# A change to a kernel

A Trainium2 kernel in Tile for eight cores. Each change is traced through the code before it is run; then its result is given, and at the end why.

## The inputs

From the reference program:

~~~python
kernel_name = 'mk_rec_standalone_d1_rec_r8_928428'
~~~

The reference program's inputs, by name, type and shape, before any split over the cores:

~~~text
r_strength: bfloat16 [512, 4, 4]
r_x: bfloat16 [512, 256]
L0_rec_er_W1: bfloat16 [256, 256]
L0_rec_er_b1: bfloat16 [256]
L0_rec_er_g1: bfloat16 [256]
L0_rec_er_be1: bfloat16 [256]
L0_rec_er_W2: bfloat16 [2048, 256]
L0_rec_er_b2: bfloat16 [2048]
L0_rec_ei_W1: bfloat16 [256, 256]
L0_rec_ei_b1: bfloat16 [256]
L0_rec_ei_g1: bfloat16 [256]
L0_rec_ei_be1: bfloat16 [256]
L0_rec_ei_W2: bfloat16 [2048, 256]
L0_rec_ei_b2: bfloat16 [2048]
L0_rec_Wq_r: bfloat16 [512, 512]
L0_rec_bq_r: bfloat16 [512]
L0_rec_Wq_i: bfloat16 [512, 512]
L0_rec_bq_i: bfloat16 [512]
L0_rec_Wk_r: bfloat16 [512, 512]
L0_rec_bk_r: bfloat16 [512]
L0_rec_Wk_i: bfloat16 [512, 512]
L0_rec_bk_i: bfloat16 [512]
L0_rec_Wv_r: bfloat16 [512, 512]
L0_rec_bv_r: bfloat16 [512]
L0_rec_Wv_i: bfloat16 [512, 512]
L0_rec_bv_i: bfloat16 [512]
L0_rec_Wo_r: bfloat16 [512, 512]
L0_rec_bo_r: bfloat16 [512]
L0_rec_Wo_i: bfloat16 [512, 512]
L0_rec_bo_i: bfloat16 [512]
L0_rec_int_Wr: bfloat16 [4, 512, 512]
L0_rec_int_Wi: bfloat16 [4, 512, 512]
L0_rec_meas_Mr: bfloat16 [512, 512]
L0_rec_meas_Mi: bfloat16 [512, 512]
L0_rec_post_W: bfloat16 [512, 512]
L0_rec_post_b: bfloat16 [512]
L0_rec_post_g: bfloat16 [512]
L0_rec_post_be: bfloat16 [512]
~~~

## The kernel

This version passes the check below.

~~~python
import numpy as np
import ml_dtypes
from concourse import mybir
AF = mybir.ActivationFunctionType
OP = mybir.AluOpType
AX = mybir.AxisListType
ET = mybir.EngineType
BF = mybir.dt.bfloat16
F32 = mybir.dt.float32
ALL = ("core_a", "core_b", "hbm")
P = "L0_rec_"
TINY = 2.0 ** -60
LNEXP = "natural_log_exp_and_others"
def input_shard_spec():
    return {"r_x": (ALL, None), "r_strength": (ALL, None, None)}
def _ap(t):
    return t[tuple(slice(None) for _ in t.shape)]
def _consts():
    c = np.zeros((128, 432), np.float32)
    p = np.arange(128)
    c[p, p] = 1.0
    for m in range(64):
        c[m + 64, 128 + m] = 1.0
        c[m, 128 + 64 + m] = -1.0
    c[p, 256 + p % 32] = 1.0
    c[p, 288 + p % 8] = 1.0
    c[p, 296 + p % 64] = 1.0
    c[p, 360 + p % 64] = -1.0
    c[:, 424:432] = np.where(p[:, None] % 8 == np.arange(8)[None], 0.0, -1e30)
    return c.astype(ml_dtypes.bfloat16)
def kernel(tc, ins, outs):
    with tc.manual_schedule(engines={ET.PE, ET.Activation, ET.DVE, ET.SP, ET.Pool}):
        _body(tc, ins, outs)
SEGS = ((0, 2, 256), (1, 4, 128), (3, 4, 128))
QS = ((0, 0, slice(0, 256, 2)), (0, 128, slice(256, 512, 2)), (1, 0, slice(1, 512, 4)), (2, 0, slice(3, 512, 4)))
def _body(tc, ins, outs):
    nc = tc.nc
    I = lambda n: _ap(ins[P + n])
    cdram = nc.inline_tensor(_consts(), "kconsts")
    with tc.sbuf_pool(name="w", bufs=1) as wp, tc.sbuf_pool(name="k", bufs=2) as kp, \
            tc.psum_pool(name="ps", bufs=8) as pp:
        def bank(dt=F32, n=512):
            return pp.tile([128, n], dt, name="bank", tag="bank")
        mm = nc.tensor.matmul
        V, A_, G = nc.vector, nc.scalar, nc.gpsimd
        rowt = wp.tile([1, 2, 256], BF, name="rowt")
        one1 = wp.tile([1, 64], BF, name="one1")
        V.memset(one1[:], 1.0)
        browA = wp.tile([128, 128], BF, name="browA")
        V.memset(browA[:], 0.0)
        zero = wp.tile([128, 512], BF, name="zero")
        V.memset(zero[:], 0.0)
        browB = wp.tile([128, 128], BF, name="browB")
        V.memset(browB[:], 0.0)
        cst = wp.tile([128, 432], BF, name="cst")
        ident = cst[:, 0:128]
        perm = cst[:, 128:256]
        msk = cst[:, 288:296]
        d64 = cst[:, 296:360]
        xn = wp.tile([64, 256], BF, name="xn")
        w1n = wp.tile([128, 2, 2, 256], BF, name="w1n")
        a128 = lambda n: I(n).rearrange("(a b) -> a b", b=128)
        a64 = lambda n: I(n).rearrange("(a b) -> a b", b=64)
        w2T = wp.tile([128, 2, 2, 2048], BF, name="w2T")
        w2n = wp.tile([128, 2, 16, 256], BF, name="w2n")
        G.dma_start(out=cst[:], in_=cdram[:, :])
        nc.sync.dma_start(out=xn[:], in_=_ap(ins["r_x"]))
        A_.dma_start(out=w1n[:, 0], in_=I("er_W1").rearrange("(c p) k -> p c k", p=128))
        nc.sync.dma_start(out=w1n[:, 1], in_=I("ei_W1").rearrange("(c p) k -> p c k", p=128))
        for r, t in enumerate(("er", "ei")):
            G.dma_start(out=rowt[:, r], in_=I(t + "_b1").unsqueeze(0))
        for r, t in enumerate(("er", "ei")):
            for g in range(4):
                nc.sync.dma_start(out=w2n[:, r, 4 * g:4 * g + 4],
                                  in_=I(t + "_W2")[512 * g:512 * g + 512].rearrange("(c p) k -> p c k", p=128))
        for r, t in enumerate(("er", "ei")):
            (A_ if r == 0 else G).dma_start(out=browA[2 * r:2 * r + 2, :], in_=a128(t + "_g1"))
            (A_ if r == 0 else G).dma_start(out=browA[4 + 2 * r:6 + 2 * r, :], in_=a128(t + "_be1"))
        for r, t in enumerate(("er", "ei")):
            (A_ if r == 0 else G).dma_start(out=browA[32 + 16 * r:48 + 16 * r, :], in_=a128(t + "_b2"))
        for o, nm in ((0, "bq"), (8, "bk")):
            for r, t in enumerate(("_r", "_i")):
                G.dma_start(out=browB[o:o + 8, 64 * r:64 * r + 64], in_=a64(nm + t))
        for r, t in enumerate(("_r", "_i")):
            G.dma_start(out=browB[16 + 4 * r:20 + 4 * r, :], in_=a128("bv" + t))
        A_.preload_act_table(AF.Gelu)
        st = wp.tile([128, 2, 4], BF, name="st")
        pbt = wp.tile([128, 3, 256], BF, name="pbt")
        BD = wp.tile([128, 8, 2, 128], BF, name="BD")
        def late_loads():
            for r, t in enumerate(("_r", "_i")):
                G.dma_start(out=browB[32 + 2 * r:34 + 2 * r, :], in_=a128("bq" + t)[0:2])
            for r, t in enumerate(("_r", "_i")):
                G.dma_start(out=browB[24 + 4 * r:28 + 4 * r, :], in_=a128("bo" + t))
            G.memset(BD[:], 0.0)
        def later_loads():
            for i in range(2):
                G.dma_start(out=st[64 * i:64 * i + 64],
                            in_=_ap(ins["r_strength"]).rearrange("b (s i) j -> i b s j", i=2)[i])
            for k, t in enumerate(("post_b", "post_g", "post_be")):
                for o in range(2):
                    G.dma_start(out=pbt[64 * o:64 * o + 64, k],
                                in_=I(t)[256 * o:256 * o + 256].unsqueeze(0).broadcast_to([64, 256]))
        wq = {}
        for nm in ("Wq", "Wk", "Wv", "Wo"):
            wq[nm] = wp.tile([128, 2, 4, 512], BF, name=nm)
            for r, t in enumerate(("_r", "_i")):
                nc.sync.dma_start_transpose(out=wq[nm][:, r], in_=I(nm + t))
        iw = []
        for s, (e0, es, w) in enumerate(SEGS):
            iw.append([wp.tile([128, 4, 4, w], BF, name=f"iw{s}{k}") for k in range(2)])
            for k, t in enumerate(("int_Wr", "int_Wi")):
                nc.sync.dma_start_transpose(out=iw[s][k][:].rearrange("p c n e -> p c (n e)"),
                                            in_=I(t).rearrange("n e k -> (n e) k")[e0::es])
        mw = wp.tile([128, 2, 4, 512], BF, name="mw")
        for r, t in enumerate(("meas_Mr", "meas_Mi")):
            nc.sync.dma_start_transpose(out=mw[:, r], in_=I(t))
        pw = wp.tile([128, 4, 512], BF, name="pw")
        nc.sync.dma_start_transpose(out=pw[:], in_=I("post_W"))
        onec = wp.tile([128, 1], BF, name="onec")
        V.memset(onec[:], 1.0)
        e8 = wp.tile([128, 1], F32, name="e8")
        V.memset(e8[:], 1e-8)
        l8 = wp.tile([128, 1], F32, name="l8")
        V.memset(l8[:], float(np.log(0.125)))
        nh = wp.tile([128, 1], F32, name="nh")
        V.memset(nh[:], -0.5)
        epsc = wp.tile([128, 2], F32, name="epsc")
        V.memset(epsc[:, 0:1], 0.0)
        V.memset(epsc[:, 1:2], 256 * 1e-5)
        tny = wp.tile([128, 1], F32, name="tny")
        V.memset(tny[:], TINY)
        def warm(n, w=512):
            wb = bank()
            for _ in range(n):
                mm(wb[:, 0:w], lhsT=zero[:, 0:128], rhs=zero[:, 0:w], start=True, stop=True)
        def rsqrt_pool(out, in_, eps, sgn=None):
            t = kp.tile([128, 1], F32, name="rsq")
            if sgn is None:
                V.tensor_scalar(t[:], in_, eps, None, OP.add)
            else:
                V.tensor_scalar(t[:], in_, sgn, eps, OP.mult, OP.add)
            G.tensor_tensor(out, t[:], nh[:], OP.pow)
        warm(6)
        tb = bank(BF, 1024)
        for c in range(2):
            nc.tensor.transpose(tb[:, 64 * c:64 * c + 64], xn[:, 128 * c:128 * c + 128], ident[0:64, 0:64])
        xT = wp.tile([128, 2, 64], BF, name="xT")
        V.tensor_copy(xT[:].rearrange("p a b -> p (a b)"), tb[:, 0:128])
        w1T = wp.tile([128, 2, 2, 256], BF, name="w1T")
        for r in range(2):
            tw = bank(BF, 1024)
            for k in range(2):
                for c in range(2):
                    nc.tensor.transpose(tw[:, 256 * k + 128 * c:256 * k + 128 * c + 128],
                                        w1n[:, r, c, 128 * k:128 * k + 128], ident)
            V.tensor_copy(w1T[:, r].rearrange("p a b -> p (a b)"), tw[:, 0:512])
        def w2t(r, g, eng):
            tw = bank(BF, 1024)
            for k in range(2):
                for c in range(4):
                    nc.tensor.transpose(tw[:, 512 * k + 128 * c:512 * k + 128 * c + 128],
                                        w2n[:, r, 4 * g + c, 128 * k:128 * k + 128], ident)
            if eng is None:
                A_.copy(w2T[:, r, 0, 512 * g:512 * g + 512], tw[:, 0:512])
                V.tensor_copy(w2T[:, r, 1, 512 * g:512 * g + 512], tw[:, 512:1024])
            else:
                eng(w2T[:, r, :, 512 * g:512 * g + 512], tw[:].rearrange("p (k m) -> p k m", k=2))
        hp = bank()
        for r in range(2):
            mm(hp[64 * r:64 * r + 64, 0:256], lhsT=one1[:], rhs=rowt[:, r], start=True, stop=False)
        for r in range(2):
            for k in range(2):
                mm(hp[64 * r:64 * r + 64, 0:256], lhsT=xT[:, k, :], rhs=w1T[:, r, k, :], start=False, stop=(k == 1))
        bs = kp.tile([128, 6], F32, name="bs")
        mv = kp.tile([128, 2], F32, name="mv")
        V.bn_stats(bs[:], hp[:, 0:256])
        V.bn_aggr(mv[:], bs[:])
        rst = kp.tile([128, 1], F32, name="rst")
        rsqrt_pool(rst[:], mv[:, 1:2], 1e-5)
        late_loads()
        w2t(0, 0, A_.copy)
        w2t(0, 1, V.tensor_copy)
        bps = bank(BF, 1024)
        nc.tensor.transpose(bps[:, 0:128], browA[:], ident)
        bcA = wp.tile([128, 64], F32, name="bcA")
        xh = wp.tile([128, 256], BF, name="xh")
        V.tensor_scalar(xh[:], hp[:, 0:256], mv[:, 0:1], rst[:], OP.subtract, OP.mult)
        V.tensor_copy(bcA[:], bps[:, 0:64])
        w2t(0, 2, A_.copy)
        w2t(0, 3, V.tensor_copy)
        tp = bank(BF, 1024)
        for c in range(2):
            nc.tensor.transpose(tp[:, 128 * c:128 * c + 128], xh[:, 128 * c:128 * c + 128], ident)
        hT = wp.tile([128, 2, 2, 64], BF, name="hT")
        for r in range(2):
            for c in range(2):
                A_.activation(hT[:, r, c, :], tp[:, 128 * c + 64 * r:128 * c + 64 * r + 64], AF.Gelu,
                              bias=bcA[:, 4 + 2 * r + c:5 + 2 * r + c], scale=bcA[:, 2 * r + c:2 * r + c + 1])
        sT = wp.tile([128, 2, 4, 256], BF, name="sT")
        def sproj(r):
            sps = [bank(), bank()]
            vec = (r,)
            for hb in range(2):
                for cc in range(2):
                    if hb not in vec:
                        a = 32 + 16 * r + 2 * hb + cc
                        sel = ident[:, a:a + 13:4].unsqueeze(1).unsqueeze(3).broadcast_to([128, 8, 4, 8])
                        mm(sps[hb][:, 256 * cc:256 * cc + 256], lhsT=browA[:], rhs=sel, start=(cc == 0), stop=False,
                           skip_group_check=True)
            for n, hb in ((0, 0), (0, 1), (1, 0), (1, 1), (2, 0), (2, 1), (3, 0), (3, 1)):
                for cc in range(2):
                    o = sps[hb][:, 256 * cc:256 * cc + 256].rearrange("p (g n b) -> p n g b", g=8, n=4)[:, n]
                    m0 = n * 512 + (2 * hb + cc) * 128
                    for k in range(2):
                        mm(o, lhsT=w2T[:, r, k, m0:m0 + 128], rhs=hT[:, r, k, :],
                           start=(hb in vec and k == 0 and n == 0 and cc == 0), stop=(k == 1), skip_group_check=True)
                if r == 0 and (n, hb) == (1, 1):
                    w2t(1, 2, V.tensor_copy)
                if n == 3:
                    dst = sT[:, r, 2 * hb:2 * hb + 2, :]
                    if hb in vec:
                        for cc in range(2):
                            a = 32 + 16 * r + 2 * hb + cc
                            V.tensor_tensor(dst[:, cc].rearrange("p (g n b) -> p g n b", g=8, n=4),
                                            sps[hb][:, 256 * cc:256 * cc + 256].rearrange(
                                                "p (g n b) -> p g n b", g=8, n=4),
                                            bcA[:, a:a + 13:4].unsqueeze(1).unsqueeze(3).broadcast_to([128, 8, 4, 8]),
                                            OP.add)
                    else:
                        A_.copy(dst.rearrange("p a b -> p (a b)"), sps[hb][:])
        w2t(1, 0, V.tensor_copy)
        w2t(1, 1, A_.copy)
        sproj(0)
        w2t(1, 3, V.tensor_copy)
        sproj(1)
        bpb = bank(BF, 1024)
        nc.tensor.transpose(bpb[:, 0:128], browB[:], ident)
        bcB = wp.tile([128, 36], F32, name="bcB")
        V.tensor_copy(bcB[:], bpb[:, 0:36])
        later_loads()
        S = wp.tile([128, 2, 2, 128], BF, name="S")
        G.tensor_tensor(S[:].rearrange("p a c (j b) -> p (a c j) b", b=64),
                        st[:].rearrange("p a j -> p (a j)").unsqueeze(2).broadcast_to([128, 8, 64]),
                        d64.unsqueeze(1).broadcast_to([128, 8, 64]), OP.mult)
        avg = wp.tile([128, 2, 64], F32, name="avg")
        G.tensor_scalar(avg[:], d64.unsqueeze(1).broadcast_to([128, 2, 64]), 1.0 / 512, None, OP.mult)
        qT = wp.tile([128, 8, 256], BF, name="qT")
        qP = wp.tile([128, 8, 256], BF, name="qP")
        kT = wp.tile([128, 8, 256], BF, name="kT")
        vv = wp.tile([128, 2, 2, 512], BF, name="vv")
        def proj(nm, dst, bo, hp_, eng):
            ps = bank()
            for q in range(2):
                h = 2 * hp_ + q
                for k in range(4):
                    for r in range(2):
                        mm(ps[64 * r:64 * r + 64, 256 * q:256 * q + 256], lhsT=wq[nm][:, r, k, 64 * h:64 * h + 64],
                           rhs=sT[:, r, k, :], start=(k == 0), stop=(k == 3))
            if eng == 0:
                for q in range(2):
                    h = 2 * hp_ + q
                    A_.activation(dst[:, h, :], ps[:, 256 * q:256 * q + 256], AF.Identity, bias=bcB[:, bo + h:bo + h + 1])
            else:
                V.tensor_tensor(dst[:, 2 * hp_:2 * hp_ + 2, :], ps[:].rearrange("p (a b) -> p a b", a=2),
                                bcB[:, bo + 2 * hp_:bo + 2 * hp_ + 2].unsqueeze(2).broadcast_to([128, 2, 256]), OP.add)
            return ps
        def qproj(hp_):
            ps = proj("Wq", qT, 0, hp_, 0)
            hs = slice(2 * hp_, 2 * hp_ + 2)
            v = ps[:].rearrange("p (a b) -> p a b", a=2)
            bias = bcB[:, hs].unsqueeze(2).broadcast_to([128, 2, 256])
            V.tensor_tensor(qP[0:64, hs, :], v[64:128], bias[64:128], OP.add)
            V.scalar_tensor_tensor(qP[64:128, hs, :], v[0:64], -1.0, bias[0:64], OP.mult, OP.subtract)
        def qpair(r):
            ps = bank()
            for p in range(2):
                for k in range(4):
                    mm(ps[:, 256 * p:256 * p + 256], lhsT=wq["Wq"][:, r, k, 128 * p:128 * p + 128], rhs=sT[:, r, k, :],
                       start=(p == 0 and k == 0), stop=(k == 3), skip_group_check=True)
            v = ps[:].rearrange("p (a b) -> p a b", a=2)
            b0 = 32 + 2 * r
            for o in range(2):
                sl = slice(64 * o, 64 * o + 64)
                hs = slice(o, 4, 2)
                bias = bcB[sl, b0:b0 + 2].unsqueeze(2).broadcast_to([64, 2, 256])
                for p in range(2):
                    A_.activation(qT[64 * r:64 * r + 64, 2 * p + o, :], ps[sl, 256 * p:256 * p + 256], AF.Identity,
                                  bias=bcB[sl, b0 + p:b0 + p + 1])
                if r == 1:
                    V.tensor_tensor(qP[0:64, hs, :], v[sl], bias, OP.add)
                else:
                    V.scalar_tensor_tensor(qP[64:128, hs, :], v[sl], -1.0, bias, OP.mult, OP.subtract)
        def scores(hc):
            sc = bank()
            mm(sc[:], lhsT=ident,
               rhs=cst[:, 424:432].unsqueeze(1).broadcast_to([128, 64, 8]), start=True, stop=False,
               skip_group_check=True)
            for a in range(2):
                lq = (qT, qP)[a]
                for hh in range(4):
                    h = 4 * hc + hh
                    for t in range(2):
                        c0 = 256 * a + 32 * (2 * hh + t)
                        for j in range(4):
                            g = 128 * t + 32 * j
                            mm(sc[32 * j:32 * j + 32, c0:c0 + 32],
                               lhsT=lq[:, h, g:g + 32], rhs=kT[:, h, g:g + 32], start=False, stop=True,
                               skip_group_check=True)
            return sc
        def softmax_ops(hc, sc):
            red = kp.tile([128, 64], F32, name="red")
            m2 = kp.tile([128, 32], F32, name="m2")
            mg = kp.tile([128, 8, 4], F32, name="mg")
            mx = kp.tile([128, 8], F32, name="mx")
            sm = kp.tile([128, 8], F32, name="sm")
            wt = kp.tile([128, 8, 4], BF, name="wt")
            we = kp.tile([128, 8, 32], BF, name="we")
            wT = kp.tile([128, 8, 32], BF, name="wT")
            def bd(j, eng):
                o = BD[32 * j:32 * j + 32, 4 * hc:4 * hc + 4, :, 32 * j:32 * j + 32].rearrange("p h t f -> p (h t) f")
                eng(o, wT[32 * j:32 * j + 32])
            return dict(
                red=lambda: V.tensor_reduce(red[:], sc[:].rearrange("p (g b) -> p g b", b=8), AX.X, OP.max),
                sq=lambda: V.tensor_tensor(red[:], red[:], red[:], OP.mult),
                m2=lambda: V.tensor_tensor(m2[:], red[:, 0:32], red[:, 32:64], OP.add),
                ln=lambda: A_.activation(m2[:], m2[:], AF.Ln, bias=e8[:]),
                mag=lambda: A_.activation(mg[:].rearrange("p a b -> p (a b)"), m2[:], AF.Exp, bias=l8[:], scale=0.5),
                mx=lambda: V.tensor_reduce(mx[:], mg[:], AX.X, OP.max),
                sub=lambda: V.tensor_tensor(mg[:], mg[:], mx[:].unsqueeze(2).broadcast_to([128, 8, 4]), OP.subtract),
                exp=lambda: A_.activation(mg[:], mg[:], AF.Exp),
                sum=lambda: V.tensor_reduce(sm[:], mg[:], AX.X, OP.add),
                rec=lambda: V.reciprocal(sm[:], sm[:]),
                wt=lambda: V.tensor_tensor(wt[:], mg[:], sm[:].unsqueeze(2).broadcast_to([128, 8, 4]), OP.mult),
                we=lambda: V.tensor_tensor(we[:].rearrange("p a (b c) -> p (a b) c", c=8),
                                           wt[:].rearrange("p a b -> p (a b)").unsqueeze(2).broadcast_to([128, 32, 8]),
                                           msk.unsqueeze(1).broadcast_to([128, 32, 8]), OP.mult),
                tr=lambda: V.transpose(wT[:].rearrange("p a b -> p (a b)"), we[:].rearrange("p a b -> p (a b)")),
                bd0=lambda: [bd(j, V.tensor_copy) for j in range(2)],
                bd1=lambda: [bd(j, V.tensor_copy) for j in range(2, 4)],
                bdx=lambda: [bd(j, e) for j, e in enumerate((V.tensor_copy, G.tensor_copy, V.tensor_copy, G.tensor_copy))],
                bdm=lambda: [bd(j, e) for j, e in enumerate((V.tensor_copy, V.tensor_copy, A_.copy, G.tensor_copy))],
            )
        def steps(ops, names):
            for n in names.split():
                ops[n]()
        def vproj(t, r, eng):
            ps = bank()
            for k in range(4):
                mm(ps[:], lhsT=sT[:, r, k, 128 * t:128 * t + 128], rhs=wq["Wv"][:, r, k, :], start=(k == 0), stop=(k == 3))
            (A_.copy if eng == 0 else V.tensor_copy)(vv[:, t, r, :], ps[:])
        oT = [wp.tile([128, 4, 256], BF, name=f"oT{r}") for r in range(2)]
        def attn_out(hc, r, obs):
            for cc in range(2):
                ob = obs[r, cc] = bank()
                for t in range(2):
                    for par in range(2):
                        h = 4 * hc + 2 * cc + par
                        mm(ob[64 * par:64 * par + 64, 128 * t:128 * t + 128],
                           lhsT=vv[:, t, r, 64 * h:64 * h + 64], rhs=BD[:, h, t, :], start=True, stop=True)
        def out_evac(hc, r, cc, ob, eng):
            b = bcB[:, 16 + 4 * r + 2 * hc + cc:17 + 4 * r + 2 * hc + cc]
            if eng == 0:
                A_.activation(oT[r][:, 2 * hc + cc, :], ob[:, 0:256], AF.Identity, bias=b)
            else:
                V.tensor_scalar(oT[r][:, 2 * hc + cc, :], ob[:, 0:256], b, None, OP.add)
        aT = [wp.tile([128, 4, 4, 2, 32], BF, name=f"aT{r}") for r in range(3)]
        wops = {}
        def wo(hc, r, ep):
            if hc == 0:
                wops[r, ep] = bank()
            ps = wops[r, ep]
            for e2 in range(2):
                ec = 2 * ep + e2
                o = ps[:, 256 * e2:256 * e2 + 256].rearrange("p (n g f) -> p g n f", n=4, g=8)
                for c in (2 * hc, 2 * hc + 1):
                    mm(o, lhsT=wq["Wo"][:, r, c, 128 * ec:128 * ec + 128], rhs=oT[r][:, c, :],
                       start=(c == 0 and e2 == 0), stop=(c == 3), skip_group_check=True)
            if hc == 1:
                b0 = 24 + 4 * r + 2 * ep
                dst = aT[r][:, 2 * ep:2 * ep + 2].rearrange("p e n t f -> p e (n t f)")
                if r == 1:
                    for e2 in range(2):
                        A_.activation(dst[:, e2], ps[:, 256 * e2:256 * e2 + 256], AF.Identity,
                                      bias=bcB[:, b0 + e2:b0 + e2 + 1])
                else:
                    V.tensor_tensor(dst, ps[:].rearrange("p (e f) -> p e f", e=2),
                                    bcB[:, b0:b0 + 2].unsqueeze(2).broadcast_to([128, 2, 256]), OP.add)
        def neg(ep):
            V.tensor_scalar(aT[2][:, 2 * ep:2 * ep + 2].rearrange("p e n t f -> p (e n t f)"),
                            aT[1][:, 2 * ep:2 * ep + 2].rearrange("p e n t f -> p (e n t f)"), -1.0, None, OP.mult)
        RI = [None] * 4
        def integ(q_, w):
            s, c0, _ = QS[q_]
            if RI[q_] is None:
                RI[q_] = bank()
            kq = [(k, q) for k in range(4) for q in range(2)]
            if q_ == 0:
                kq = [(k + 2 * g, q) for g in range(2) for q in (1, 0) for k in range(2)]
            for i, (k, q) in enumerate(kq):
                a = aT[((0, 2), (1, 0))[q][w]]
                for n in range(4):
                    h, f = 64 * (n % 2), 256 * q + 128 * (n // 2)
                    mm(RI[q_][h:h + 64, f:f + 128], lhsT=a[:, k, n].rearrange("p t f -> p (t f)"),
                       rhs=iw[s][w][:, k, n, c0:c0 + 128], start=(w == 0 and i == 0 and n < 2),
                       stop=(w == 1 and k == 3), skip_group_check=True)
        class Quarter:
            def __init__(self, i):
                self.i = i
                self.sq = wp.tile([128, 2, 256], BF, name=f"sqr{i}")
                self.rib = wp.tile([128, 2, 256], BF, name=f"rib{i}")
                self.m2 = wp.tile([128, 256], BF, name=f"mq{i}")
                self.lg = wp.tile([128, 256], F32, name=f"lg{i}")
                self.rv = wp.tile([128, 256], BF, name=f"rv{i}")
                self.z = wp.tile([128, 256], BF, name=f"z{i}")
                self.u = wp.tile([128, 2, 256], BF, name=f"u{i}")
                self.c = wp.tile([128, 2, 256], BF, name=f"c{i}")
            def sq3(self):
                A_.activation(self.sq[:].rearrange("p q f -> p (q f)"), RI[self.i][:], AF.Square)
                V.tensor_tensor(self.m2[:], self.sq[:, 0], self.sq[:, 1], OP.add)
                A_.copy(self.rib[:].rearrange("p q f -> p (q f)"), RI[self.i][:])
            def sqr(self, rib_act):
                A_.activation(self.sq[:].rearrange("p q f -> p (q f)"), RI[self.i][:], AF.Square)
                V.tensor_tensor(self.m2[:], self.sq[:, 0], self.sq[:, 1], OP.add)
                (A_.copy if rib_act else V.tensor_copy)(self.rib[:].rearrange("p q f -> p (q f)"), RI[self.i][:])
            def lnexp(self):
                G.tensor_scalar(self.z[:], self.m2[:], 0.0, None, OP.is_equal)
                A_.activation(self.lg[:], self.m2[:], AF.Ln, bias=tny[:])
                A_.activation(self.rv[:], self.lg[:], AF.Exp, scale=-0.5)
            def unit(self):
                V.tensor_tensor(self.u[:], self.rib[:], self.rv[:].unsqueeze(1).broadcast_to([128, 2, 256]), OP.mult)
            def mix_u(self):
                self.A = bank()
                av = self.A[:].rearrange("p (q d e) -> p q d e", q=2, d=2)
                for d in range(2):
                    for i in range(2):
                        mm(av[:, :, d], lhsT=S[:, i, d], rhs=self.u[:, :, 128 * i:128 * i + 128],
                           start=(d == 0 and i == 0), stop=(i == 1), skip_group_check=True)
            def mix_z(self, zsep=False):
                self.C = bank()
                for d in range(2):
                    for i in range(2):
                        mm(self.C[:, 128 * d:128 * d + 128], lhsT=S[:, i, d], rhs=self.z[:, 128 * i:128 * i + 128],
                           start=(d == 0 and i == 0), stop=(zsep and i == 1), skip_group_check=True)
            def vsum(self):
                V.tensor_tensor(self.rv[:], self.c[:, 0], self.c[:, 1], OP.add)
                V.tensor_tensor(self.rv[:], self.C[:, 0:256], self.rv[:], OP.add)
            def dots(self):
                V.tensor_tensor(self.c[:].rearrange("p q f -> p (q f)"), self.A[:],
                                self.u[:].rearrange("p q f -> p (q f)"), OP.mult)
            def mix_split(self):
                self.Ad = [bank(), bank()]
                self.Cd = [bank(), bank()]
                for d in range(2):
                    for i in range(2):
                        mm(self.Ad[d][:, 0:256].rearrange("p (q e) -> p q e", q=2), lhsT=S[:, i, d],
                           rhs=self.u[:, :, 128 * i:128 * i + 128], start=(i == 0), stop=(i == 1))
                for d in range(2):
                    for i in range(2):
                        mm(self.Cd[d][:, 0:128], lhsT=S[:, i, d], rhs=self.z[:, 128 * i:128 * i + 128],
                           start=(i == 0), stop=False, skip_group_check=True)
            def dots_split(self, d):
                f = slice(128 * d, 128 * d + 128)
                V.tensor_tensor(self.c[:, :, f], self.Ad[d][:, 0:256].rearrange("p (q e) -> p q e", q=2),
                                self.u[:, :, f], OP.mult)
            def dsum_split(self, d):
                f = slice(128 * d, 128 * d + 128)
                for q in range(2):
                    mm(self.Cd[d][:, 0:128], lhsT=ident, rhs=self.c[:, q, f], start=False, stop=(q == 1),
                       skip_group_check=True)
            def weigh_split(self, d):
                V.tensor_tensor(tq[:, d, :, QS[self.i][2]], self.rib[:, :, 128 * d:128 * d + 128],
                                self.Cd[d][:, 0:128].unsqueeze(1).broadcast_to([128, 2, 128]), OP.mult)
            def dsum(self):
                for q in range(2):
                    mm(self.C[:, 0:256], lhsT=ident, rhs=self.c[:, q], start=False, stop=(q == 1), skip_group_check=True)
            def ccopy(self):
                A_.copy(self.rv[:], self.C[:, 0:256])
            def weigh(self, eng, copied=False, qs=(0, 1)):
                out = tq[:, :, :, QS[self.i][2]].rearrange("p t q e -> p q t e")
                cv = (self.rv[:] if copied else self.C[:, 0:256]).rearrange("p (t e) -> p t e", t=2)
                for q in qs:
                    eng.tensor_tensor(out[:, q], self.rib[:, q].rearrange("p (t e) -> p t e", t=2), cv, OP.mult)
        tq = wp.tile([128, 2, 2, 512], BF, name="tq")
        def tail():
            sps = [bank(), bank()]
            s3 = wp.tile([128, 4, 3, 64], BF, name="s3")
            for cp in range(2):
                v = sps[cp][:, 0:256].rearrange("p (c k b) -> p c k b", c=2, k=2)
                for cc in range(2):
                    for q in range(2):
                        for i in range(2):
                            e = 128 * (2 * cp + cc)
                            mm(v[:, cc, q, :], lhsT=tq[:, i, q, e:e + 128], rhs=d64, start=(i == 0), stop=(i == 1))
                (V.tensor_copy if cp == 0 else A_.copy)(s3[:, 2 * cp:2 * cp + 2, 1:3], v)
            for cp in range(2):
                V.tensor_scalar(s3[:, 2 * cp:2 * cp + 2, 0], s3[:, 2 * cp:2 * cp + 2, 2], -1.0, None, OP.mult)
            warm(1)
            ssq = wp.tile([128, 4, 2, 64], BF, name="ssq")
            V.tensor_tensor(ssq[:], s3[:, :, 1:3], s3[:, :, 1:3], OP.mult)
            amp = wp.tile([128, 4, 64], BF, name="amp")
            po = bank()
            npb = bank()
            mps = [bank(), bank()]
            for op_ in range(2):
                mp = mps[op_]
                for w, k in ((0, 1), (1, 0)):
                    for d in range(4):
                        for o2 in range(2):
                            oc = 2 * op_ + o2
                            mm(mp[:, 128 * o2:128 * o2 + 128], lhsT=mw[:, w, d, 128 * oc:128 * oc + 128],
                               rhs=s3[:, d, k:k + 2].rearrange("p q b -> p (q b)"),
                               start=(w == 0 and d == 0 and o2 == 0), stop=(w == 1 and d == 3), skip_group_check=True)
            for d in range(4):
                for q in range(2):
                    for o in range(2):
                        mm(npb[64 * o:64 * o + 64, 0:1], lhsT=ssq[:, d, q, :], rhs=onec[:],
                           start=(d == 0 and q == 0), stop=(d == 3 and q == 1))
            msq = [kp.tile([128, 2, 2, 64], F32, name="msq") for _ in range(2)]
            ma = [kp.tile([128, 2, 64], F32, name="ma") for _ in range(2)]
            def msquare(op_):
                A_.activation(msq[op_][:].rearrange("p o q b -> p (o q b)"), mps[op_][:, 0:256], AF.Square)
                V.tensor_tensor(ma[op_][:], msq[op_][:, :, 0, :], msq[op_][:, :, 1, :], OP.add)
            def mroot(op_):
                A_.activation(amp[:, 2 * op_:2 * op_ + 2], ma[op_][:], AF.Exp, scale=0.5)
            msquare(0)
            A_.activation(ma[0][:], ma[0][:], AF.Ln, bias=tny[:])
            msquare(1)
            mroot(0)
            A_.activation(ma[1][:], ma[1][:], AF.Ln, bias=tny[:])
            mroot(1)
            A_.preload_act_table(AF.Gelu)
            rn = kp.tile([128, 1], F32, name="rn")
            rsqrt_pool(rn[:], npb[:, 0:1], 1e-8)
            ap_ = bank()
            am_ = bank()
            av_ = avg[:].rearrange("p a b -> p (a b)")
            mm(ap_[:, 1:2], lhsT=av_, rhs=epsc[:, 1:2], start=True, stop=False, skip_group_check=True)
            for k in range(4):
                for o in range(2):
                    mm(po[64 * o:64 * o + 64, 0:256], lhsT=amp[:, k, :], rhs=pw[:, k, 256 * o:256 * o + 256],
                       start=(k == 0), stop=(k == 3))
            warm(2)
            y = kp.tile([128, 256], F32, name="y")
            sums = kp.tile([128, 2], F32, name="sums")
            V.scalar_tensor_tensor(y[:], po[:, 0:256], rn[:], pbt[:, 0, :], OP.mult, OP.add, accum_out=sums[:, 0:1])
            y2 = kp.tile([128, 256], F32, name="y2")
            V.scalar_tensor_tensor(y2[:], y[:], 1.0, y[:], OP.mult, OP.mult, accum_out=sums[:, 1:2])
            mm(am_[:, 0:1], lhsT=av_, rhs=sums[:, 0:1], start=True, stop=True)
            me = kp.tile([128, 2], F32, name="me")
            V.tensor_scalar(me[:, 0:1], am_[:, 0:1], -1.0, None, OP.mult)
            V.tensor_scalar(me[:, 1:2], me[:, 0:1], me[:, 0:1], -1.0, OP.mult, OP.mult)
            mm(ap_[:, 1:2], lhsT=av_, rhs=sums[:, 1:2], start=False, stop=True, skip_group_check=True)
            nv = kp.tile([128, 1], F32, name="nv")
            V.tensor_scalar(nv[:], ap_[:, 1:2], me[:, 1:2], None, OP.add)
            rs2 = kp.tile([128, 1], F32, name="rs2")
            G.tensor_tensor(rs2[:], nv[:], nh[:], OP.pow)
            V.scalar_tensor_tensor(y[:], y[:], me[:, 0:1], pbt[:, 1, :], OP.add, OP.mult)
            V.scalar_tensor_tensor(y[:], y[:], rs2[:], pbt[:, 2, :], OP.mult, OP.add)
            return y
        qpair(0)
        qpair(1)
        for i in range(2, 4):
            qproj(i)
        proj("Wk", kT, 8, 0, 0)
        proj("Wk", kT, 8, 1, 0)
        A_.preload_act_table_set(LNEXP)
        proj("Wk", kT, 8, 2, 1)
        sc0 = scores(0)
        s0 = softmax_ops(0, sc0)
        steps(s0, "red sq m2 ln mag")
        proj("Wk", kT, 8, 3, 1)
        steps(s0, "mx sub exp")
        vproj(0, 1, 0)
        sc1 = scores(1)
        s1 = softmax_ops(1, sc1)
        steps(s0, "sum rec")
        steps(s1, "red")
        steps(s0, "wt")
        steps(s1, "sq")
        steps(s0, "we")
        steps(s1, "m2")
        steps(s0, "tr bdx")
        vproj(1, 1, 0)
        steps(s1, "ln mag")
        vproj(0, 0, 0)
        steps(s1, "mx sub exp")
        vproj(1, 0, 0)
        steps(s1, "sum rec wt we")
        ob0 = {}
        attn_out(0, 1, ob0)
        out_evac(0, 1, 0, ob0[1, 0], 0)
        out_evac(0, 1, 1, ob0[1, 1], 1)
        warm(1)
        attn_out(0, 0, ob0)
        steps(s1, "tr bdm")
        wo(0, 1, 0)
        out_evac(0, 0, 0, ob0[0, 0], 0)
        wo(0, 1, 1)
        out_evac(0, 0, 1, ob0[0, 1], 1)
        ob1 = {}
        for r in (1, 0):
            attn_out(1, r, ob1)
            for cc in range(2):
                out_evac(1, r, cc, ob1[r, cc], cc)
        wo(0, 0, 0)
        wo(0, 0, 1)
        wo(1, 1, 0)
        wo(1, 0, 0)
        wo(1, 1, 1)
        wo(1, 0, 1)
        neg(0)
        neg(1)
        Q = [Quarter(i) for i in range(4)]
        integ(0, 0)
        integ(0, 1)
        Q[0].sqr(False)
        Q[0].lnexp()
        Q[0].unit()
        integ(1, 0)
        integ(1, 1)
        Q[1].sqr(False)
        Q[1].lnexp()
        integ(2, 0)
        Q[1].unit()
        integ(2, 1)
        Q[0].mix_u()
        Q[0].mix_z(True)
        Q[0].dots()
        Q[2].sqr(True)
        Q[2].lnexp()
        Q[0].vsum()
        Q[0].weigh(G, True)
        integ(3, 0)
        integ(3, 1)
        Q[2].unit()
        Q[1].mix_u()
        Q[2].mix_u()
        Q[1].mix_z()
        Q[2].mix_z()
        Q[3].sq3()
        Q[1].dots()
        Q[3].lnexp()
        Q[2].dots()
        warm(1, 128)
        Q[1].dsum()
        Q[1].ccopy()
        Q[1].weigh(G, True)
        Q[2].dsum()
        Q[2].ccopy()
        Q[3].unit()
        Q[3].mix_split()
        Q[2].weigh(V, qs=(0,))
        Q[2].weigh(G, True, qs=(1,))
        Q[3].dots_split(0)
        Q[3].dots_split(1)
        warm(1, 128)
        Q[3].dsum_split(0)
        Q[3].dsum_split(1)
        warm(2)
        Q[3].weigh_split(0)
        Q[3].weigh_split(1)
        yo = wp.tile([128, 256], BF, name="yo")
        every = wp.tile([128, 8, 256], BF, name="every")
        ov = _ap(outs[0]).rearrange("(r b) (o f) -> o b r f", r=8, o=2)
        parts = [slice(0, 24), slice(24, 64), slice(64, 104), slice(104, 128)]
        with tc.collective(replica_groups=[list(range(8))], shared_outs=[every[p] for p in parts], sems=len(parts)) as cc:
            y = tail()
            A_.activation(yo[:], y[:], AF.Gelu)
            for i, p in enumerate(parts):
                cc.remote_dma_broadcast_einops(every[p], yo[p], remote_sem=cc.sems[i], repeat="R p f -> S p R f")
            for i, p in enumerate(parts):
                cc.wait_inc(cc.sems[i], 16, acquire=[every[p]])
        for i, p in enumerate(parts):
            (nc.sync if i % 2 == 0 else A_).dma_start(out=ov[p.start // 64, p.start % 64:p.start % 64 + p.stop - p.start],
                                                      in_=every[p])
~~~

## The check

Each version is built for the chip and then run in the instruction-level simulator with its race detector on. The run must end, and the outputs must be finite and agree with the reference within bounds. A version can fail by a data race, a semaphore race, a deadlock, NaN or inf, wrong values, a read of memory that it has not written, or a refusal by the build. The simulator fills memory that was never written with NaN and refuses most reads of bytes that still belong to an earlier tile. Tile gives a tile its slot at its first write; tiles of one tag take their slots in the order in which the code first writes them, while other ready work may be reordered; a deadlock over slots is found when the kernel is built.

## Change 1, to the kernel above

~~~diff
--- before.py
+++ after.py
@@ -89,7 +89,8 @@
         BD = wp.tile([128, 8, 2, 128], BF, name="BD")
         def late_loads():
             for r, t in enumerate(("_r", "_i")):
-                G.dma_start(out=browB[32 + 2 * r:34 + 2 * r, :], in_=a128("bq" + t)[0:2])
+                for o, nm in ((32, "bq"), (36, "bk")):
+                    G.dma_start(out=browB[o + 2 * r:o + 2 * r + 2, :], in_=a128(nm + t)[0:2])
             for r, t in enumerate(("_r", "_i")):
                 G.dma_start(out=browB[24 + 4 * r:28 + 4 * r, :], in_=a128("bo" + t))
             G.memset(BD[:], 0.0)
@@ -125,9 +126,6 @@
         V.memset(l8[:], float(np.log(0.125)))
         nh = wp.tile([128, 1], F32, name="nh")
         V.memset(nh[:], -0.5)
-        epsc = wp.tile([128, 2], F32, name="epsc")
-        V.memset(epsc[:, 0:1], 0.0)
-        V.memset(epsc[:, 1:2], 256 * 1e-5)
         tny = wp.tile([128, 1], F32, name="tny")
         V.memset(tny[:], TINY)
         def warm(n, w=512):
@@ -236,15 +234,15 @@
         sproj(1)
         bpb = bank(BF, 1024)
         nc.tensor.transpose(bpb[:, 0:128], browB[:], ident)
-        bcB = wp.tile([128, 36], F32, name="bcB")
-        V.tensor_copy(bcB[:], bpb[:, 0:36])
-        later_loads()
+        bcB = wp.tile([128, 40], F32, name="bcB")
+        V.tensor_copy(bcB[:], bpb[:, 0:40])
         S = wp.tile([128, 2, 2, 128], BF, name="S")
-        G.tensor_tensor(S[:].rearrange("p a c (j b) -> p (a c j) b", b=64),
-                        st[:].rearrange("p a j -> p (a j)").unsqueeze(2).broadcast_to([128, 8, 64]),
-                        d64.unsqueeze(1).broadcast_to([128, 8, 64]), OP.mult)
         avg = wp.tile([128, 2, 64], F32, name="avg")
-        G.tensor_scalar(avg[:], d64.unsqueeze(1).broadcast_to([128, 2, 64]), 1.0 / 512, None, OP.mult)
+        def build_s():
+            G.tensor_tensor(S[:].rearrange("p a c (j b) -> p (a c j) b", b=64),
+                            st[:].rearrange("p a j -> p (a j)").unsqueeze(2).broadcast_to([128, 8, 64]),
+                            d64.unsqueeze(1).broadcast_to([128, 8, 64]), OP.mult)
+            G.tensor_scalar(avg[:], d64.unsqueeze(1).broadcast_to([128, 2, 64]), 1.0 / 512, None, OP.mult)
         qT = wp.tile([128, 8, 256], BF, name="qT")
         qP = wp.tile([128, 8, 256], BF, name="qP")
         kT = wp.tile([128, 8, 256], BF, name="kT")
@@ -265,32 +263,25 @@
                 V.tensor_tensor(dst[:, 2 * hp_:2 * hp_ + 2, :], ps[:].rearrange("p (a b) -> p a b", a=2),
                                 bcB[:, bo + 2 * hp_:bo + 2 * hp_ + 2].unsqueeze(2).broadcast_to([128, 2, 256]), OP.add)
             return ps
-        def qproj(hp_):
-            ps = proj("Wq", qT, 0, hp_, 0)
-            hs = slice(2 * hp_, 2 * hp_ + 2)
-            v = ps[:].rearrange("p (a b) -> p a b", a=2)
-            bias = bcB[:, hs].unsqueeze(2).broadcast_to([128, 2, 256])
-            V.tensor_tensor(qP[0:64, hs, :], v[64:128], bias[64:128], OP.add)
-            V.scalar_tensor_tensor(qP[64:128, hs, :], v[0:64], -1.0, bias[0:64], OP.mult, OP.subtract)
-        def qpair(r):
+        def qturn(hs):
+            V.tensor_copy(qP[0:64, hs, :], qT[64:128, hs, :])
+            V.tensor_scalar(qP[64:128, hs, :], qT[0:64, hs, :], -1.0, None, OP.mult)
+        def pair(nm, dst, r, b0, engs):
             ps = bank()
             for p in range(2):
                 for k in range(4):
-                    mm(ps[:, 256 * p:256 * p + 256], lhsT=wq["Wq"][:, r, k, 128 * p:128 * p + 128], rhs=sT[:, r, k, :],
+                    mm(ps[:, 256 * p:256 * p + 256], lhsT=wq[nm][:, r, k, 128 * p:128 * p + 128], rhs=sT[:, r, k, :],
                        start=(p == 0 and k == 0), stop=(k == 3), skip_group_check=True)
-            v = ps[:].rearrange("p (a b) -> p a b", a=2)
-            b0 = 32 + 2 * r
+            b0 += 2 * r
             for o in range(2):
                 sl = slice(64 * o, 64 * o + 64)
-                hs = slice(o, 4, 2)
-                bias = bcB[sl, b0:b0 + 2].unsqueeze(2).broadcast_to([64, 2, 256])
-                for p in range(2):
-                    A_.activation(qT[64 * r:64 * r + 64, 2 * p + o, :], ps[sl, 256 * p:256 * p + 256], AF.Identity,
-                                  bias=bcB[sl, b0 + p:b0 + p + 1])
-                if r == 1:
-                    V.tensor_tensor(qP[0:64, hs, :], v[sl], bias, OP.add)
+                if engs[o] == 0:
+                    for p in range(2):
+                        A_.activation(dst[64 * r:64 * r + 64, 2 * p + o, :], ps[sl, 256 * p:256 * p + 256], AF.Identity,
+                                      bias=bcB[sl, b0 + p:b0 + p + 1])
                 else:
-                    V.scalar_tensor_tensor(qP[64:128, hs, :], v[sl], -1.0, bias, OP.mult, OP.subtract)
+                    V.tensor_tensor(dst[64 * r:64 * r + 64, o:4:2, :], ps[sl].rearrange("p (a b) -> p a b", a=2),
+                                    bcB[sl, b0:b0 + 2].unsqueeze(2).broadcast_to([64, 2, 256]), OP.add)
         def scores(hc):
             sc = bank()
             mm(sc[:], lhsT=ident,
@@ -532,10 +523,8 @@
             A_.preload_act_table(AF.Gelu)
             rn = kp.tile([128, 1], F32, name="rn")
             rsqrt_pool(rn[:], npb[:, 0:1], 1e-8)
-            ap_ = bank()
             am_ = bank()
             av_ = avg[:].rearrange("p a b -> p (a b)")
-            mm(ap_[:, 1:2], lhsT=av_, rhs=epsc[:, 1:2], start=True, stop=False, skip_group_check=True)
             for k in range(4):
                 for o in range(2):
                     mm(po[64 * o:64 * o + 64, 0:256], lhsT=amp[:, k, :], rhs=pw[:, k, 256 * o:256 * o + 256],
@@ -545,25 +534,32 @@
             sums = kp.tile([128, 2], F32, name="sums")
             V.scalar_tensor_tensor(y[:], po[:, 0:256], rn[:], pbt[:, 0, :], OP.mult, OP.add, accum_out=sums[:, 0:1])
             y2 = kp.tile([128, 256], F32, name="y2")
-            V.scalar_tensor_tensor(y2[:], y[:], 1.0, y[:], OP.mult, OP.mult, accum_out=sums[:, 1:2])
+            V.scalar_tensor_tensor(y2[:], y[:], 1.0 / 512, y[:], OP.mult, OP.mult, accum_out=sums[:, 1:2])
             mm(am_[:, 0:1], lhsT=av_, rhs=sums[:, 0:1], start=True, stop=True)
-            me = kp.tile([128, 2], F32, name="me")
-            V.tensor_scalar(me[:, 0:1], am_[:, 0:1], -1.0, None, OP.mult)
-            V.tensor_scalar(me[:, 1:2], me[:, 0:1], me[:, 0:1], -1.0, OP.mult, OP.mult)
-            mm(ap_[:, 1:2], lhsT=av_, rhs=sums[:, 1:2], start=False, stop=True, skip_group_check=True)
+            m2 = kp.tile([128, 1], F32, name="m2")
+            A_.activation(m2[:], am_[:, 0:1], AF.Square)
+            me = kp.tile([128, 1], F32, name="me")
+            A_.mul(me[:], am_[:, 0:1], -1.0)
+            oth = kp.tile([128, 1], F32, name="oth")
+            for o in range(2):
+                V.tensor_scalar(oth[64 * o:64 * o + 64], sums[64 - 64 * o:128 - 64 * o, 1:2], 1e-5, None, OP.add)
             nv = kp.tile([128, 1], F32, name="nv")
-            V.tensor_scalar(nv[:], ap_[:, 1:2], me[:, 1:2], None, OP.add)
+            V.scalar_tensor_tensor(nv[:], oth[:], sums[:, 1:2], m2[:], OP.add, OP.subtract)
             rs2 = kp.tile([128, 1], F32, name="rs2")
             G.tensor_tensor(rs2[:], nv[:], nh[:], OP.pow)
-            V.scalar_tensor_tensor(y[:], y[:], me[:, 0:1], pbt[:, 1, :], OP.add, OP.mult)
+            V.scalar_tensor_tensor(y[:], y[:], me[:], pbt[:, 1, :], OP.add, OP.mult)
             V.scalar_tensor_tensor(y[:], y[:], rs2[:], pbt[:, 2, :], OP.mult, OP.add)
             return y
-        qpair(0)
-        qpair(1)
-        for i in range(2, 4):
-            qproj(i)
-        proj("Wk", kT, 8, 0, 0)
-        proj("Wk", kT, 8, 1, 0)
+        pair("Wq", qT, 0, 32, (0, 0))
+        later_loads()
+        build_s()
+        pair("Wq", qT, 1, 32, (0, 1))
+        qturn(slice(0, 4))
+        proj("Wq", qT, 0, 2, 0)
+        proj("Wq", qT, 0, 3, 1)
+        qturn(slice(4, 8))
+        pair("Wk", kT, 0, 36, (0, 1))
+        pair("Wk", kT, 1, 36, (0, 1))
         A_.preload_act_table_set(LNEXP)
         proj("Wk", kT, 8, 2, 1)
         sc0 = scores(0)
@@ -577,23 +573,21 @@
         steps(s0, "sum rec")
         steps(s1, "red")
         steps(s0, "wt")
-        steps(s1, "sq")
-        steps(s0, "we")
-        steps(s1, "m2")
-        steps(s0, "tr bdx")
+        steps(s1, "sq m2")
+        steps(s0, "we tr bdx")
         vproj(1, 1, 0)
         steps(s1, "ln mag")
         vproj(0, 0, 0)
         steps(s1, "mx sub exp")
         vproj(1, 0, 0)
-        steps(s1, "sum rec wt we")
+        steps(s1, "sum rec wt")
         ob0 = {}
         attn_out(0, 1, ob0)
         out_evac(0, 1, 0, ob0[1, 0], 0)
         out_evac(0, 1, 1, ob0[1, 1], 1)
         warm(1)
         attn_out(0, 0, ob0)
-        steps(s1, "tr bdm")
+        steps(s1, "we tr bdm")
         wo(0, 1, 0)
         out_evac(0, 0, 0, ob0[0, 0], 0)
         wo(0, 1, 1)
@@ -650,10 +644,10 @@
         Q[2].ccopy()
         Q[3].unit()
         Q[3].mix_split()
-        Q[2].weigh(V, qs=(0,))
         Q[2].weigh(G, True, qs=(1,))
         Q[3].dots_split(0)
         Q[3].dots_split(1)
+        Q[2].weigh(V, qs=(0,))
         warm(1, 128)
         Q[3].dsum_split(0)
         Q[3].dsum_split(1)
@@ -663,7 +657,7 @@
         yo = wp.tile([128, 256], BF, name="yo")
         every = wp.tile([128, 8, 256], BF, name="every")
         ov = _ap(outs[0]).rearrange("(r b) (o f) -> o b r f", r=8, o=2)
-        parts = [slice(0, 24), slice(24, 64), slice(64, 104), slice(104, 128)]
+        parts = [slice(32 * i, 32 * i + 32) for i in range(4)]
         with tc.collective(replica_groups=[list(range(8))], shared_outs=[every[p] for p in parts], sems=len(parts)) as cc:
             y = tail()
             A_.activation(yo[:], y[:], AF.Gelu)
~~~

### Trace

1. The diff, hunk by hunk.
 - `late_loads`: adds DMAs into `browB` rows 36 to 39 from `bk`.
 - `epsc` tile and its two memsets are removed.
 - `bcB` grows from 36 to 40 columns. `later_loads()` and the writes of `S` and `avg` move later, the writes into `build_s`.
 - `qproj` and `qpair` become `qturn` and `pair`, touching `qT`, `qP`, `kT` and tag `bank`.
 - Tail: `ap_` and its matmuls go. `y2` gains a 1/512 scale. New `kp` tiles `m2` and `oth`; `me` shrinks to one column.
 - Call order: `pair`, `later_loads`, `build_s`, `pair`, `qturn`, `proj`, and `pair` for Wk.
 - Softmax: s1's `sq m2` before s0's `we tr bdx`; s1's `we` after `attn_out(0, 0)`.
 - `Q[2].weigh(V, qs=(0,))` moves after `dots_split(1)`.
 - `parts` becomes four slices of 32.

2. Bias rows. Earlier fills of `browB` are 0-7 `bq`, 8-15 `bk`, 16-23 `bv`, 24-31 `bo`. The loop `for o, nm in ((32, "bq"), (36, "bk"))` with `r` 0 and 1 writes 32-33, 36-37, 34-35, 38-39. No element is written twice after the memset. `a128("bk_r")[0:2]` is elements 0-255, which are heads 0 to 3. `late_loads()` is called before the transpose of `browB`, and `V.tensor_copy(bcB[:], bpb[:, 0:40])` covers column 39. The transpose writes 128 columns of `bpb`, so columns 36-39 hold written data.

3. `pair`, first trip: `pair("Wq", qT, 0, 32, (0, 0))`. For p=0, columns 0-255 receive output rows 0-127, which are head 0 on partitions 0-63 and head 1 on 64-127. For p=1, columns 256-511 receive heads 2 and 3. Does `start=(p == 0 and k == 0)` spoil p=1? The first matmul clears the bits of the whole bank in all four quadrants; p=1, k=0 finds clear bits and overwrites, as the Trainium skill's PSUM page states. The columns are disjoint, so both sums are right.

4. Evacuation in `pair`. With o=1, p=1, r=0, ACT reads `ps[64:128, 256:512]` with bias `bcB[64:128, 33]` and writes `qT[0:64, 3, :]`. Column 33 is `browB` row 33, elements 128-255 of `bq_r`; partition 64 is element 192, head 3's first. Correct.
 The V branch, `pair("Wk", kT, 1, 36, (0, 1))`, o=1: `dst[64:128, 1:4:2, :]` is [64, 2, 256], heads 1 and 3. The inputs are `ps[64:128]` as [64, 2, 256] and `bcB[64:128, 38:40]` broadcast. One input is PSUM and one SBUF, both from partition 64, so neither the single-PSUM-input rule nor the two-SBUF-quadrant rule is touched.

5. Could ACT and V collide on that bank? ACT reads partitions 0-63 and V 64-127, which are separate quadrants; Tile additionally orders same-bank pairs. No collision can arise.

6. Does `qturn` give the same `qP`? Formerly `qP[0:64]` held imaginary plus bias and `qP[64:128]` held the negative of real plus bias. `qturn` copies `qT[64:128]` and multiplies `qT[0:64]` by -1.0, on already rounded bf16, and negation adds no rounding.
 Heads 0-3: both `pair` calls come first, r=0 filling partitions 0-63 and r=1 64-127. Heads 4-7: `proj("Wq", qT, 0, 2, 0)` and `proj("Wq", qT, 0, 3, 1)` fill 4-5 and 6-7 with `bcB` columns 4-7. All eight heads are written before `scores(0)` and `scores(1)`. Each DVE instruction of `qturn` has a single tensor input, so the two-input quadrant hazard does not exist here.

7. `kT` coverage: `pair` covers heads 0-3 for both r, `proj` 2 covers 4-5 before `scores(0)`, and `proj` 3 covers 6-7 before `scores(1)`. `scores(0)` uses only 0-3.

8. Moved `S` and `avg`. Readers are `mix_u`, `mix_z`, `mix_split` and the tail; all come after `build_s()`. `st` is loaded by `later_loads()` on the line before, and Tile orders Pool's read behind those DMAs. `pbt` is read only in the tail. `BD` was zeroed in `late_loads`, before Pool's copies.

9. Softmax reordering. Each `kp` tag (`red`, `we`, `wT` and so on) has two bufs and two tiles so far. On V, s1's `wt` is followed by `out_evac(0, 1, 1)`, which waits for `attn_out(0, 1)`, which needs `BD` heads 0-3 from s0's `bdx`, earlier. s1's `we` waits for nothing later. `attn_out(1, r)` follows `bdm`. No cycle.

10. Does name `m2` in the tail collide with softmax's `m2` in `kp`? The tag has two bufs; softmax uses [128, 32] twice and the tail's [128, 1] is the third tile. Its slot was s0's, whose last reader is `mag`, far earlier on ACT, the same engine that writes the new tile. Slots take the largest size. Every element read, [128, 1], is written by the Square. The reuse is legal.

11. Tail arithmetic. `y2` accumulates y²/512 over 256 columns per partition, so row b's mean square is split between partitions b and b+64. `oth`, o=0: `oth[0:64]` from `sums[64:128, 1:2]` plus 1e-5; o=1: `oth[64:128]` from `sums[0:64, 1:2]`. Then `nv` = (`oth` + own) - `m2`, mean square plus 1e-5 minus mean squared. The old eps was 2 × 256e-5 / 512 = 1e-5, the same. `am_` holds the mean on all 128 partitions, since `av_` repeats `d64` twice. `me` is -mean, and `y + me` matches the old use. Operands in the `nv` instruction start at partition 0.

12. ACT reads `am_` twice after `preload_act_table(AF.Gelu)`. Is Square safe under another table? The Trainium skill's ScalarE page says a load is placed before any activation that needs one, so at worst time is lost. `A_.mul` takes a constant. Both write fp32 SBUF.

13. Slots of `bank`. From `RI[0]` as tile 1: A0 is 4, C0 5, RI3 6, A1 7, A2 8, C1 9, C2 10, warm 11, Ad/Cd 12-15, warm 16 and 17, `sps` 18 and 19. C2 is now freed after `dots_split(1)` on V. Could a cycle form? `dots_split` needs Ad (12, 13), whose slots in a rotation came from tiles 4 and 5, already consumed by Q[0]. In a rotation warm 16 would follow A2, whose `dots` is earlier on V. In a rotation tile 18 would follow C2, whose V read waits for `dsum` and stands behind `dots_split(1)`. Tail live set is at most `mps` two, `npb`, `po`, warm and `am_`: six. No deadlock over slots.

14. `Q[2].weigh` halves: V writes `tq[:, :, 0, 1::4]`, Pool `tq[:, :, 1, 1::4]`, `weigh_split` `3::4`. The elements are disjoint, and `tail` reads after all.

15. `parts`: 0-31, 32-63, 64-95, 96-127 cover `every`. `ov` indices are [0, 0:32], [0, 32:64], [1, 0:32], [1, 32:64]. Does the count 16 depend on partitions? The passing slices of 24 and 40 both met 16, so it does not follow the size. One sem per part remains, and `acquire` names the same slice.

16. Removed names: `epsc`, `ap_`, `qproj` and `qpair` have no remaining readers. SBUF growth is a few bytes.

17. Forecast: no fault was met. The riskiest new access is the tail's `m2` in softmax's tag, closed by `mag`'s earlier read; next is the half-swap of `sums`, closed by both trips of `oth`. A pass is expected, with residual doubt over unseen builder rules.

Verdict before the run: it passes the check (chance of passing: 88 in 100).

### Result

The version passed the check.

## Why change 1 passed

A near version read memory that it had not written, or went out of bounds:

~~~text
concourse.bass_interp.WorkerFailure: Worker process crashed during simulation: 1 (exit code 1), 2 (exit code 1), 3 (exit code 1), 4 (exit code 1), 5 (exit code 1), 6 (exit code 1), 7 (exit code 1), 8 (exit code 1)
Worker 1 raised RuntimeError: Attempt to read data for sbuf tensor st_146 (id: 16) accessed memory that's uninitialized
(The other workers' errors are in this exception's `raised`, and on stderr.)
~~~

From that version to this one:

~~~diff
--- before.py
+++ after.py
@@ -238,9 +238,10 @@
         V.tensor_copy(bcB[:], bpb[:, 0:40])
         S = wp.tile([128, 2, 2, 128], BF, name="S")
-        G.tensor_tensor(S[:].rearrange("p a c (j b) -> p (a c j) b", b=64),
-                        st[:].rearrange("p a j -> p (a j)").unsqueeze(2).broadcast_to([128, 8, 64]),
-                        d64.unsqueeze(1).broadcast_to([128, 8, 64]), OP.mult)
         avg = wp.tile([128, 2, 64], F32, name="avg")
-        G.tensor_scalar(avg[:], d64.unsqueeze(1).broadcast_to([128, 2, 64]), 1.0 / 512, None, OP.mult)
+        def build_s():
+            G.tensor_tensor(S[:].rearrange("p a c (j b) -> p (a c j) b", b=64),
+                            st[:].rearrange("p a j -> p (a j)").unsqueeze(2).broadcast_to([128, 8, 64]),
+                            d64.unsqueeze(1).broadcast_to([128, 8, 64]), OP.mult)
+            G.tensor_scalar(avg[:], d64.unsqueeze(1).broadcast_to([128, 2, 64]), 1.0 / 512, None, OP.mult)
         qT = wp.tile([128, 8, 256], BF, name="qT")
         qP = wp.tile([128, 8, 256], BF, name="qP")
@@ -552,4 +553,5 @@
         pair("Wq", qT, 0, 32, (0, 0))
         later_loads()
+        build_s()
         pair("Wq", qT, 1, 32, (0, 1))
         qturn(slice(0, 4))
~~~

The delicate place is the moved load of `st`. `later_loads()` no longer runs beside the allocation of `S`; it is called after `pair("Wq", qT, 0, 32, (0, 0))`, and it alone writes `st`. The Pool instruction that builds `S` reads `st[:]`, so the code must emit it after those DMAs. Putting it in `build_s()` and calling that on the line after `later_loads()` does this, and Tile then makes the read wait for the DMAs.

The near version calls `later_loads()` in the same late place but keeps `G.tensor_tensor(S[:]...` where `S` is allocated, before any write of `st`. A dependency is drawn on an access already recorded, so nothing made that read wait. Its message says so: `sbuf tensor st_146` "accessed memory that's uninitialized". It names the tensor, not the instruction; that `tensor_tensor` is the only printed reader of `st`. That `st` was unwritten comes from the message, and the order from the code.

In the earlier kernel `later_loads()` stood directly before the `S` instruction. `avg` reads `d64` of `cst`, not `st`, so its move was not needed for this. Every reader of `S` and `avg` (`mix_u`, `mix_z`, `mix_split`, the tail) follows `build_s()`.

The trace in hindsight. The forecast was right. Step 8 decided it: `st` is loaded by `later_loads()` on the line before `build_s()`, which is the order the near version lacks. Step 17 ranked the tail's `m2` and the swap of `sums` as riskiest and left this place out.

Step 2 is false in "Earlier fills of `browB` are ... 24-31 `bo`": rows 24-31 are loaded in `late_loads`, after the loop that fills 32-39. The rows are still disjoint and all precede the transpose.

Step 15 inferred the count 16 from the passing slices; each of eight senders adds 2, which gives 16. The build and the simulator found no fault in the bank rotation of step 13 or in the tag reuse of step 10. Chip behaviour: not run.

To carry over. When a load helper's call is moved later, find each reader of the tiles it fills and check that the reader is emitted after the new call, since a read traced before the write has nothing to wait for.
